# A change to a kernel

A Trainium2 kernel in Tile. Each change is traced through the code before it is run; then its result is given, and at the end why.

## The inputs

From the reference program:

~~~python
kernel_name = 'mk_seq_postln_d4_jaxref_r4_6b13e6'
~~~

The reference program's inputs, by name, type and shape:

~~~text
L0_attn_x: float32 [2, 1024, 1024]
L0_attn_Wqk_w: float32 [256, 1024]
L0_attn_Wqk_b: float32 [256]
L0_attn_Wv_w: float32 [128, 1024]
L0_attn_Wv_b: float32 [128]
L0_attn_Wo_w: float32 [1024, 128]
L0_attn_Wo_b: float32 [1024]
L0_ffn_up: float32 [16, 64, 256]
L0_ffn_down: float32 [16, 256, 64]
L0_ffn_perm: int32 [1024]
L1_attn_conv_w: float32 [3, 1024, 768]
L1_attn_conv_b: float32 [768]
L1_attn_wq: float32 [256, 16, 64]
L1_attn_bq: float32 [16, 64]
L1_attn_wk: float32 [256, 16, 64]
L1_attn_bk: float32 [16, 64]
L1_attn_wv: float32 [256, 16, 64]
L1_attn_bv: float32 [16, 64]
L1_attn_wo: float32 [16, 64, 256]
L1_attn_bo: float32 [256]
L1_attn_proj_w: float32 [256, 1024]
L1_attn_proj_b: float32 [1024]
L1_ffn_weight: float32 [1024, 1024]
L1_ffn_bias: float32 [1024]
L1_ffn_gate_w: float32 [8, 1024]
L1_ffn_in_channel_scale: float32 [8, 1024]
L1_ffn_out_channel_scale: float32 [8, 1024]
L2_attn_in_proj_w: float32 [1024, 4096]
L2_attn_conv_w: float32 [2048, 4]
L2_attn_conv_b: float32 [2048]
L2_attn_x_proj_w: float32 [96, 2048]
L2_attn_dt_proj_w: float32 [2048, 64]
L2_attn_dt_bias: float32 [2048]
L2_attn_A_log: float32 [2048, 16]
L2_attn_D_param: float32 [2048]
L2_attn_out_proj_w: float32 [1024, 2048]
L2_attn_dt_ln_w: float32 [64]
L2_attn_B_ln_w: float32 [16]
L2_attn_C_ln_w: float32 [16]
L2_ffn_w_packed: int32 [1024, 512]
L2_ffn_w_scales: float32 [1024, 8]
L2_ffn_perm: int32 [1024]
L2_ffn_bias: float32 [1024]
L3_attn_Wqkv: float32 [1024, 768]
L3_attn_bqkv: float32 [768]
L3_attn_Wo: float32 [256, 1024]
L3_attn_bo: float32 [1024]
L3_ffn_base_W: float32 [1024, 1024]
L3_ffn_base_b: float32 [1024]
L3_ffn_router_W: float32 [15, 1024]
L3_ffn_router_b: float32 [15]
L3_ffn_A: float32 [8, 16, 1024]
L3_ffn_B: float32 [8, 1024, 16]
L3_ffn_expert_map: int32 [15]
~~~

## The kernel

This version passes the check below. Parts that the changes do not touch are left out, as marked.

~~~python
import math
from contextlib import ExitStack
import concourse.bass as bass
import concourse.tile as tile
from concourse import mybir
from concourse.masks import make_identity
F = mybir.dt.float32
I = mybir.dt.int32
R = mybir.dt.float32r
AF = mybir.ActivationFunctionType
ALU = mybir.AluOpType
AX = mybir.AxisListType
PSUM = bass.MemoryType.PSUM
DRAM = bass.MemoryType.DRAM
P = 128
B = 2
S = 1024
D = 1024
NT = S // P
KD = D // P
HALF = 512
WB = 8
class Net:
    def __init__(self, ctx, tc, ins, out):
        self.tc, self.nc, self.i, self.out = tc, tc.nc, ins, out
        nc = self.nc
        self.const = ctx.enter_context(tc.tile_pool(name="const", bufs=1))
        self.wp = ctx.enter_context(tc.tile_pool(name="wp", bufs=WB))
        self.bp = ctx.enter_context(tc.tile_pool(name="bp", bufs=2))
        self.sp = ctx.enter_context(tc.tile_pool(name="sp", bufs=3))
        self.pp = ctx.enter_context(tc.tile_pool(name="pp", bufs=8, space=PSUM))
        self.dp = ctx.enter_context(tc.tile_pool(name="dp", bufs=1, space=DRAM))
# ... lines 33 to 35 left out
        self.x = c.tile([P, NT, D], F, name="x")
# ... lines 37 to 39 left out
        self.ident = c.tile([P, P], F, name="ident")
        make_identity(nc, self.ident)
# ... lines 42 to 48 left out
    def nm(self, s):
        self.count += 1
        return f"{s}_{self.count}"
    def ps(self):
        return self.pp.tile([P, HALF], F, tag="ps", name=self.nm("ps"))
    def small(self, shape, tag, dtype=F):
        return self.sp.tile(shape, dtype, tag=tag, name=self.nm(tag))
    def w(self, src=None, rows=P):
        t = self.wp.tile([P, 1024], F, tag="w", name=self.nm("w"))
        if src is not None:
            n = src.shape[-1]
            self.nc.sync.dma_start(t[:rows, :n], src)
        return t
    def param(self, pool, name, shape, dtype=F):
        t = pool.tile(shape, dtype, name=self.nm(name))
        self.nc.sync.dma_start(t, self.i[name])
        return t
    def row(self, name):
        t = self.bp.tile([P, D], F, tag="row", name=self.nm("row"))
        self.nc.sync.dma_start(t, self.i[name].partition_broadcast(P))
        return t
    def evac(self, out, in_):
        self.evacs += 1
        if self.evacs % 2:
            self.nc.vector.tensor_copy(out, in_)
        else:
            self.nc.scalar.copy(out, in_)
    def mm(self, out, pairs):
        n = len(pairs)
        for j, (lhsT, rhs) in enumerate(pairs):
            self.nc.tensor.matmul(out, lhsT, rhs, start=j == 0, stop=j == n - 1)
    def xcols(self, k, t0, n):
        return self.xT[:, k, 1 + t0 : 1 + t0 + n]
    def load_x(self, b):
        for tt in range(NT):
            self.nc.sync.dma_start(self.x[:, tt, :], self.i["x"][b, tt * P : (tt + 1) * P, :])
            self.to_xT(tt)
    def to_xT(self, tt):
        nc = self.nc
        for g in range(2):
            p = self.ps()
            for j in range(4):
                k = 4 * g + j
                nc.tensor.transpose(p[:, j * P : (j + 1) * P], self.x[:, tt, k * P : (k + 1) * P], self.ident)
            self.evac(
                self.xT[:, 4 * g : 4 * g + 4, 1 + tt * P : 1 + (tt + 1) * P],
                p.rearrange("p (k t) -> p k t", k=4),
# ... lines 96 to 101 stand in the diff
    def ln(self, tt):
        self.ln_stats(tt)
        self.ln_roots([tt])
        self.ln_scale(tt)
    def ln_stats(self, tt):
        nc = self.nc
        st = self.small([P, 2, 6], "st")
        for h in range(2):
            nc.vector.bn_stats(st[:, h, :], self.x[:, tt, h * HALF : (h + 1) * HALF])
        nc.vector.bn_aggr(self.mv[:, tt, :], st.rearrange("p a b -> p (a b)"))
    def ln_roots(self, tts):
        nc = self.nc
        v, y = [t[:, tts[0] : tts[-1] + 1, 1] for t in (self.mv, self.rs)]
        nc.vector.tensor_scalar(v, v, 1e-5, None, ALU.add)
        self.rsqrt(y, v)
    def rsqrt(self, y, v):
        nc = self.nc
        self.table()
        nc.scalar.activation(y, v, AF.Ln)
        nc.scalar.activation(y, y, AF.Exp, scale=-0.5)
        t = self.small(list(y.shape), "rsq")
        nc.vector.tensor_tensor(t, y, y, ALU.mult)
        nc.vector.tensor_tensor(t, t, v, ALU.mult)
        nc.vector.tensor_scalar(t, t, -0.5, 1.5, ALU.mult, ALU.add)
        nc.vector.tensor_tensor(y, y, t, ALU.mult)
    def ln_scale(self, tt):
        self.nc.vector.tensor_scalar(
            self.x[:, tt, :], self.x[:, tt, :], self.mv[:, tt, 0:1], self.rs[:, tt, 1:2], ALU.subtract, ALU.mult
        )
    def table(self):
        if self.other:
            self.nc.scalar.preload_act_table_set("natural_log_exp_and_others")
        self.other = False
    def softmax_rows(self, t, shape, tag):
        nc = self.nc
        p, a, n = shape
        m = self.small([p, a], tag + "m")
        nc.vector.tensor_reduce(m, t, AX.X, ALU.max)
        nc.vector.tensor_tensor(t, t, m.unsqueeze(2).to_broadcast(shape), ALU.subtract)
        nc.scalar.activation(t, t, AF.Exp)
        s = self.small([p, a], tag + "s")
        nc.vector.tensor_reduce(s, t, AX.X, ALU.add)
# ... lines 144 to 146 left out
    def l0(self, b):
# ... lines 148 to 150 left out
        row = self.row("l0_bo")
        for tt in range(NT):
# ... lines 153 to 155 left out
        xd, yd = [[self.dp.tile([D, HALF], F, name=self.nm(n)) for _ in range(2)] for n in ("xd", "yd")]
        with self.tc.tile_pool(name=self.nm("l0a"), bufs=1) as lp, self.tc.tile_pool(name=self.nm("l0b"), bufs=2) as tp:
            bias = self.param(lp, "l0_bqkv", [P, 3])
            idx = self.param(lp, "l0_perm", [P, KD], I)
            def piece(name):
                return lp.tile([P, HALF], F, tag="t", bufs=24, name=self.nm(name))
            def quad(name):
                return lp.tile([P, 4, HALF], F, tag="quad", bufs=3, name=self.nm(name))
# ... lines 164 to 176 left out
            for th in range(2):
                for s, dst in ((0, qT), (1, kT), (2, v)):
# ... lines 179 to 190 left out
                    for q in range(4):
                        nc.tensor.transpose(p[:, q * P : (q + 1) * P], st[:, q * P : (q + 1) * P], self.ident)
# ... lines 193 to 195 left out
            def maxima(th):
# ... lines 197 to 206 left out
                for n, (g, qt, kh) in enumerate(steps):
# ... lines 208 to 218 left out
                    if qt == 3 and kh:
                        p = self.ps()
                        for q in range(4):
                            nc.tensor.transpose(p[:, q * P : (q + 1) * P], nmax[g][:, q], self.ident)
                        nc.vector.tensor_tensor(qT[g][th], qT[g][th], p, ALU.add)
            def attend(th, extra):
# ... lines 225 to 235 left out
                def exps(n):
                    pts[n] = quad("pt")
                    for j, p in enumerate(pss.pop(n)):
# ... lines 239 to 249 left out
                def done(g):
# ... lines 251 to 253 left out
                    for q in range(4):
                        nc.tensor.transpose(p[:, q * P : (q + 1) * P], oT[:, q * P : (q + 1) * P], self.ident)
# ... lines 256 to 258 left out
                    on = tp.tile([P, 16, 16], F, tag="on", name=self.nm("on"))
# ... lines 260 to 282 left out
            def project(tt):
                p = self.ps()
                nc.tensor.transpose(p[:, :P], ao[:, tt, :], self.ident)
                aoT = tp.tile([P, P], F, tag="aoT", name=self.nm("aoT"))
                nc.vector.tensor_copy(aoT, p[:, :P])
                for nh in range(2):
                    p = self.ps()
                    nc.tensor.matmul(p, aoT, wo[:, nh * HALF : (nh + 1) * HALF], start=True, stop=True)
                    self.add_x(tt, nh, p)
                self.ln_stats(tt)
# ... lines 293 to 304 left out
            def blocks(th, extra):
# ... lines 306 to 310 left out
                        pss = [self.ps() for _ in range(2)]
                        for hh in range(2):
                            r = slice(64 * hh, 64 * hh + 64)
                            nc.tensor.matmul(pss[hh], up[j // 4][r, c : c + P], ts[th][j][r, :], start=True, stop=True)
                        gls[j].append(pss)
                def gelus(j):
                    gl = quad("g")
                    self.other = True
                    for m in range(2):
                        for hh in range(2):
                            nc.scalar.activation(gl[:, 2 * m + hh, :], gls[j][m][hh], AF.Gelu)
                    gls[j] = gl
                def downs(j):
                    gl = gls.pop(j)
                    po = self.ps()
                    for m in range(2):
                        for hh in range(2):
                            h = 2 * j + hh
                            nc.tensor.matmul(
                                po[64 * hh : 64 * hh + 64, :],
                                down[h // 8][:, ((h % 8) * 2 + m) * 64 : ((h % 8) * 2 + m + 1) * 64],
                                gl[:, 2 * m + hh, :],
                                start=m == 0,
                                stop=m == 1,
                            )
                    o = tp.tile([P, HALF], F, tag="o", bufs=3, name=self.nm("o"))
                    nc.vector.tensor_copy(o, po)
                    nc.gpsimd.indirect_dma_start(
                        out=yd[th][:], out_offset=bass.IndirectOffsetOnAxis(ap=idx[:, j : j + 1], axis=0), in_=o,
                        in_offset=None,
                    )
                ups(0)
                gelus(0)
                for j in range(KD):
                    if j + 1 < KD:
                        ups(j + 1)
                        gelus(j + 1)
                    downs(j)
                    for f in extra.get(j, []):
                        f()
            def back(th):
                ys = [piece("y") for _ in range(KD)]
# ... lines 353 to 367 stand in the diff
                for tt, m in zip(t4, n[:4]):
                    e.setdefault(m, []).append(lambda tt=tt: first(tt))
                e.setdefault(n[4], []).append(lambda: self.ln_roots(t4))
                for tt, m in zip(t4, n[5:]):
                    e.setdefault(m, []).append(lambda tt=tt: (self.ln_scale(tt), self.to_xT(tt)))
                return e
            def at(extra, n, f):
                extra.setdefault(n, []).append(f)
            got = {}
            with self.tc.manual_schedule():
                self.table()
                maxima(0)
                attend(0, {})
                maxima(1)
                e = line(0, project, (0, 1, 3, 4, 5, 6, 7, 8, 9))
                at(e, 9, lambda: store(0))
                at(e, 9, lambda: gather(0))
                attend(1, e)
                project(4)
                project(5)
                e = line(1, project, (-1, -1, 0, 0, 1, 1, 2, 2, 3))
                del e[-1]
                at(e, 3, lambda: store(1))
                for n in (5, 6):
                    at(e, n, lambda: gather(1, 2))
# ... lines 393 to 414 stand in the diff
            cb = self.param(lp, "l1_convb", [P, 6])
            bq = self.param(lp, "l1_bq", [P, 8])
            bk = self.param(lp, "l1_bk", [P, 8])
            bo = self.param(lp, "l1_bo", [P, 2])
            mask = lp.tile([P, P], F, name=self.nm("mask"))
            nc.gpsimd.memset(mask, 0.0)
            nc.gpsimd.affine_select(
                out=mask, in_=mask, compare_op=ALU.is_ge, fill=-1e9, base=0, pattern=[[-1, P]], channel_multiplier=1
            )
            mask4 = lp.tile([P, 4, P], R, name=self.nm("mask4"))
            nc.gpsimd.tensor_copy(mask4, mask.unsqueeze(1).to_broadcast([P, 4, P]))
            identr = lp.tile([P, P], R, name=self.nm("identr"))
# ... lines 427 to 432 stand in the diff
            cb2 = lp.tile([P, 6], F, name=self.nm("cb2"))
            nc.vector.tensor_scalar(cb2, cb, 2.0, None, ALU.mult)
            if b == 0:
                self.cvd = self.dp.tile([6, 2, P, D], F, name=self.nm("cvd"))
            def sums(eng, th, ks, outs):
                v = [
                    self.xT[:, ks, th * HALF + o : th * HALF + o + HALF].rearrange("p k (i s) -> p k i s", s=2)
                    for o in (0, 2)
                ]
                d = [v[j // 2][:, :, :, j % 2] for j in range(4)]
                for j, o in outs:
                    x, y, op = ((2, 1, ALU.add), (2, 1, ALU.subtract), (0, 2, ALU.subtract), (3, 1, ALU.subtract))[j]
                    eng.tensor_tensor(o, d[x], d[y], op)
            def moving(th, j, k):
                cs = slice(256 * (j % 2), 256 * (j % 2) + 256)
                if th == 0:
                    return (qh, kh)[j // 2][:, k, cs]
                if j // 2:
                    return self.xT[:, k, 1 + cs.start : 1 + cs.stop]
                if k == 0:
                    return u0[:, cs]
                return self.xT[:, k - 1, 1 + HALF + cs.start : 1 + HALF + cs.stop]
            def conv(th, co):
                w = {}
                def load():
                    g = [self.w(i["l1_conv"][co, 0])]
                    if b == 0 and th == 0:
                        g1, g2, t = self.w(i["l1_conv"][co, 1]), self.w(i["l1_conv"][co, 2]), self.w()
                        nc.vector.tensor_tensor(t, g[0], g2, ALU.add)
                        nc.vector.tensor_tensor(t, t, g1, ALU.add)
                        nc.vector.scalar_tensor_tensor(g1, g1, -2.0, t, ALU.mult, ALU.add)
                        for n, f in enumerate((t, g1)):
                            nc.sync.dma_start(self.cvd[co, n], f)
                        w["w"] = [t, g1, g[0], g2]
                    else:
                        es = [self.w(self.cvd[co, n]) for n in range(2)]
                        w["w"] = es + g + [self.w(i["l1_conv"][co, 2])]
                def call(j, k):
                    if k == 0 and j % 2 == 0:
                        w["p", j // 2] = self.ps()
                    nc.tensor.matmul(
                        w["p", j // 2][:, 256 * (j % 2) : 256 * (j % 2) + 256], w["w"][j][:, k * P : (k + 1) * P],
                        moving(th, j, k), start=k == 0, stop=k == KD - 1,
                    )
                    if (j, k) == (2, 1):
                        w["e"] = spool.tile([P, 256], F, tag="ce", bufs=1, name=self.nm("ce"))
                        nc.scalar.activation(w["e"], w["p", 0][:, :256], AF.Identity, bias=cb2[:, co : co + 1])
                    if (j, k) == (2, 4):
                        w["f"] = spool.tile([P, HALF], F, tag="cf", bufs=1, name=self.nm("cf"))
                        for n, op in enumerate((ALU.add, ALU.subtract)):
                            nc.vector.tensor_tensor(w["f"][:, 256 * n : 256 * n + 256], w["e"], w["p", 0][:, 256:], op)
                def last():
                    nc.vector.scalar_tensor_tensor(
                        qkv[:, co, th * HALF : (th + 1) * HALF].rearrange("p (i s) -> p s i", s=2),
                        w["f"].rearrange("p (s i) -> p s i", s=2), 0.5,
# ... lines 488 to 511 stand in the diff
                    for m in range(8):
                        p = self.ps()
                        self.mm(p, [(wt[k][:, m * P : (m + 1) * P], qkv[:, c0 + k, ts]) for k in range(2)])
                        if sc is None:
                            nc.scalar.activation(dst[:, m, :], p, AF.Identity, bias=bias[:, m : m + 1])
                        else:
                            nc.vector.tensor_scalar(dst[:, m, :], p, bias[:, m : m + 1], sc, ALU.add, ALU.mult)
                for tt in range(4):
                    for nh in range(2):
                        ns = slice(nh * HALF, (nh + 1) * HALF)
                        p = self.ps()
                        t0 = th * HALF + tt * P
                        self.mm(p, [(qkv[:, 4 + k, t0 : t0 + P], ws[4 + k][:, ns]) for k in range(2)])
                        nc.vector.tensor_tensor(vh[:, tt, ns], p, bv[:, ns], ALU.add)
            def attend(calls, per):
                units = [(tt, g) for tt in range(4) for g in range(2)]
                sc, st, pts = {}, {}, {}
                calls = list(calls)
                def other(n):
                    for f in calls[:n]:
                        f()
                    del calls[:n]
                def scores(n):
                    tt, g = units[n]
                    tk = slice(tt * P, (tt + 1) * P)
                    sc[n] = [self.ps() for _ in range(2)]
                    for par in range(2):
                        nc.tensor.matmul(
                            sc[n][par], identr, mask4.rearrange("p j k -> p (j k)"), start=True, stop=False
                        )
                    for j in range(4):
                        for par in range(2):
                            r = slice(64 * par, 64 * par + 64)
                            nc.tensor.matmul(
                                sc[n][par][:, j * P : (j + 1) * P], qh[r, 4 * g + j, tk], kh[r, 4 * g + j, tk],
                                start=False, stop=j == 3,
                            )
                def exps(n):
                    nms = []
                    for par in range(2):
                        nm = self.small([P, 4], "l1m")
                        nc.vector.tensor_reduce(
# ... lines 554 to 557 left out
                    for par in range(2):
                        s = spool.tile([P, 4, P], F, tag="s", bufs=4, name=self.nm("s"))
# ... lines 560 to 572 left out
                def turn(n):
                    pts[n] = []
                    for s, _ in st.pop(n):
                        p = self.ps()
                        for j in range(4):
                            nc.tensor.transpose(p[:, j * P : (j + 1) * P], s[:, j, :], self.ident)
                        pt = spool.tile([P, HALF], F, tag="pt", bufs=4, name=self.nm("pt"))
                        nc.vector.tensor_copy(pt, p)
                        pts[n].append(pt)
                def outputs(n):
                    tt, g = units[n]
                    po = self.ps()
                    for j in range(4):
                        for par in range(2):
                            h = 8 * g + 2 * j + par
                            nc.tensor.matmul(
                                po[64 * par : 64 * par + 64, j * P : (j + 1) * P],
                                vh[:, tt, h * 64 : (h + 1) * 64],
# ... lines 591 to 614 left out
                other(len(calls))
            o2 = {}
            def join(th, wt):
                o2[th] = spool.tile([P, 2, HALF], F, tag="o2", bufs=1, name=self.nm("o2"))
# ... lines 619 to 628 left out
            def project(tt, nh, wt):
# ... lines 630 to 638 left out
                self.add_x(tt, nh, p)
                if nh:
                    self.ln_stats(tt)
                    self.ln_roots([tt])
            def norm(tt):
                self.ln_scale(tt)
            def line(th, wt):
                calls = []
                for n in range(6):
                    if n < 4:
                        calls.append(lambda tt=4 * th + n: project(tt, 0, wt))
                    if 0 <= n - 2:
                        calls.append(lambda tt=4 * th + n - 2: self.to_xT(tt))
                    if n < 4:
                        calls.append(lambda tt=4 * th + n: project(tt, 1, wt))
                    if 0 <= n - 1 < 4:
                        calls.append(lambda tt=4 * th + n - 1: norm(tt))
                return calls
            def loads(name):
                return [self.w(i[name][k]) for k in range(2)]
            with self.tc.manual_schedule():
                self.table()
                heads(0, loads("l1_wq") + loads("l1_wk") + loads("l1_wv"))
                second = [conv(1, co) for co in range(6)]
                second[0][0]()
                calls, wo = [], []
                for co in range(6):
                    calls.append(second[co + 1][0] if co < 5 else lambda: wo.extend(loads("l1_wo")))
                    if co:
                        calls.extend(second[co][1][:2] + [second[co - 1][2]] + second[co][1][2:])
                    else:
                        calls.extend(second[co][1])
                    for tt in range(4 * co, min(4 * co + 4, NT)):
                        calls.append(lambda tt=tt: self.add_row(row, tt))
                calls.append(second[5][2])
                attend(calls, 27)
# ... lines 675 to 679 left out
                attend(line(0, wp), 2)
                join(1, wo)
                for f in line(1, wp):
                    f()
    def l1_ffn(self, b):
        nc, i = self.nc, self.i
        row = self.row("l1_fb")
        with self.tc.tile_pool(name=self.nm("l1f"), bufs=1) as lp, self.tc.tile_pool(name=self.nm("l1t"), bufs=2) as tp:
            gate = self.param(lp, "l1_gate", [P, KD, 8])
            ics = self.param(lp, "l1_ics", [8, D])
            ocs = self.param(lp, "l1_ocs", [8, D])
            ws = lp.tile([P, KD, D], R, name=self.nm("ws"))
# ... lines 692 to 696 left out
            def route(th):
# ... lines 698 to 702 left out
                for j in range(4):
                    nc.tensor.transpose(p[:, j * 8 : (j + 1) * 8], lT[:, j * P : (j + 1) * P], self.ident[:8, :8])
# ... lines 705 to 708 left out
                for j in range(4):
                    nc.tensor.transpose(p[:8, j * P : (j + 1) * P], rt[:, j, :], self.ident)
# ... lines 711 to 726 left out
            def scale_out(tt):
                for nh in range(2):
# ... lines 729 to 732 left out
                    os[tt, nh] = tp.tile([P, HALF], F, tag="os", bufs=4, name=self.nm("os"))
                    nc.scalar.copy(os[tt, nh], p)
            def product(tt, nh):
# ... lines 736 to 740 left out
                self.add_x(tt, nh, t)
                if nh:
                    self.ln_stats(tt)
                    self.ln_roots([tt])
            with self.tc.manual_schedule():
                route(0)
                for k in range(KD):
                    signs(k)
                    if k == KD - 1:
                        self.table()
# ... lines 751 to 755 left out
                for n in range(NT):
# ... lines 757 to 762 left out
                    if n >= 2:
                        self.to_xT(n - 2)
                    product(n, 1)
                    if n >= 1:
                        self.ln_scale(n - 1)
        self.to_xT(NT - 2)
        self.ln_scale(NT - 1)
        self.to_xT(NT - 1)
    def l2_attn(self, b):
        nc, i = self.nc, self.i
        NCH, N, NR = 16, 16, 64
        NF = NR + 2 * N
        SL = 8 * NCH
        with (
            self.tc.tile_pool(name=self.nm("l2a"), bufs=1) as lp,
            self.tc.tile_pool(name=self.nm("l2q"), bufs=3) as qp,
            self.tc.tile_pool(name=self.nm("l2t"), bufs=2) as tp,
        ):
# ... lines 781 to 800 left out
            def tmp(tag, bufs=2, n=HALF):
                return tp.tile([P, n], F, tag=tag, bufs=bufs, name=self.nm(tag))
            def dram(tag, shape, dtype=F):
                return [[self.dp.tile(shape, dtype, name=self.nm(tag)) for _ in range(NCH)] for _ in range(2)]
            xcd, szd, yd = [dram(t, [P, HALF]) for t in ("xcd", "szd", "yd")]
# ... lines 806 to 834 left out
            def l2_in(u, c):
                u0 = u * HALF
                p = self.ps()
                w = self.w(i["l2_in"][c])
                self.mm(p, [(w[:, k * P : (k + 1) * P], self.xcols(k, u0, HALF)) for k in range(KD)])
# ... lines 840 to 842 left out
            def l2_norm(u):
# ... lines 844 to 846 left out
                for tt in range(4):
                    nc.tensor.transpose(
                        p[:, tt * NF : (tt + 1) * NF], raw[:NF, tt * P : (tt + 1) * P], self.ident[:NF, :NF]
# ... lines 850 to 855 left out
                for j, (lo, n) in enumerate(parts):
# ... lines 857 to 861 left out
                for tt in range(4):
                    for j, (lo, n) in enumerate(parts):
# ... lines 864 to 868 left out
            def l2_spread(u, pnv):
                pT = self.ps()
                for tt in range(4):
                    nc.tensor.transpose(pT[:NF, tt * P : (tt + 1) * P], pnv[:, tt, :], self.ident)
                dbc = tp.tile([NF + 1, HALF], F, tag="dbc", bufs=2, name=self.nm("dbc"))
# ... lines 874 to 884 left out
            def l2_dt(u, c, k):
# ... lines 886 to 911 left out
                def parts():
                    hi, lo = hl[u, c] = [tp.tile([P, HALF], R, tag=t, bufs=2, name=self.nm(t)) for t in ("hi", "lo")]
# ... lines 914 to 919 left out
            def rows(k):
                u, c, q, jj = of(k)
                h = qp.tile([P, 2, HALF], F, tag="h", bufs=9, name=self.nm("h"))
# ... lines 923 to 963 left out
            def skip(u, c):
                diag[u, c] = tmp("dg", 1, P)
                nc.scalar.activation(diag[u, c], self.ident, AF.Identity, scale=dpar[:, c : c + 1])
# ... lines 967 to 971 left out
            def y_out(k, sz):
                u, c = k // SL, k % SL // 8
                nc.vector.tensor_tensor(sz, sz, py.pop((u, c)), ALU.mult)
                nc.sync.dma_start(yd[u][c][:], sz)
            def ins(u):
                def one(u, c):
                    u0 = u * HALF
                    w = {}
                    def load():
                        w["w"] = self.w(i["l2_in"][c])
                    def call(k, now):
# ... lines 983 to 985 left out
                        nc.tensor.matmul(
                            p, w["w"][:, k * P : (k + 1) * P], self.xcols(k, u0, HALF), start=k == 0, stop=k == KD - 1
                        )
                        if k == KD - 1:
# ... lines 990 to 993 left out
                            def s():
                                w["s"] = l2_silu(u, c, p)
                                self.table()
                            at(now + 3, s)
                    return load, [(call, k) for k in range(KD)]
                return [one(u, c) for c in range(NCH)]
            def xproj(u):
                def one(c2):
                    w = {}
                    def load():
                        w["x"] = self.w()
                        for n in range(2):
                            nc.sync.dma_start(w["x"][:, n * HALF : (n + 1) * HALF], xcd[u][2 * c2 + n][:])
# ... lines 1007 to 1010 left out
                    return load, [(call, n) for n in range(2)]
                return [one(c2) for c2 in range(NCH // 2)]
            def gates(u):
                zs = []
                def one(c):
                    w = {}
                    def load():
                        w["w"] = self.w(i["l2_in"][16 + c])
                    def call(k, now):
# ... lines 1020 to 1025 left out
                        if k == KD - 1:
# ... lines 1027 to 1030 left out
                            if c % 2:
                                def silu():
# ... lines 1033 to 1037 left out
                                    self.table()
                                at(now + 2, silu)
                    return load, [(call, k) for k in range(KD)]
                return [one(c) for c in range(NCH)]
            def outs(u):
                w = {}
                def load(nh, pr, c2):
                    wt = self.w(i["l2_out"][nh, c2])
                    y = self.w()[:, :HALF].rearrange("p (c t) -> p c t", c=2)
                    for cc in range(2):
                        nc.sync.dma_start(y[:, cc, :], yd[u][2 * c2 + cc][:, pr * 2 * P : (pr + 1) * 2 * P])
                    w["w", nh, pr, c2] = wt, y
                def call(nh, pr, c2, cc, t, now):
# ... lines 1051 to 1054 left out
                    last = c2 == NCH // 2 - 1 and cc == 1
                    nc.tensor.matmul(
                        p, y[:, cc, t * P : (t + 1) * P], wt[:, cc * HALF : (cc + 1) * HALF],
                        start=c2 == 0 and cc == 0, stop=last,
                    )
                    if last:
                        at(now + 1, self.add_x, 4 * u + 2 * pr + t, nh, p)
                gap = [(None,)] * 6
                return [
                    (
                        lambda v=(nh, pr, c2): load(*v),
# ... lines 1066 to 1072 left out
            with self.tc.manual_schedule():
                todo, ahead = [], []
                def take(units, lead):
                    for n, (load, calls) in enumerate(units):
                        ahead.append((len(todo) - lead, load))
                        todo.extend(calls)
# ... lines 1079 to 1086 left out
                for k in range(-BEFORE, 2 * SL + 6):
# ... lines 1088 to 1101 left out
                    def pe(last=False):
                        while batch and (last or len(batch) > n - 1):
# ... lines 1104 to 1136 left out
        return yd[1]
    def l2_dequant(self, c):
        nc, i = self.nc, self.i
        if c == 0:
            self.wq = self.dp.tile([D, D], F, name=self.nm("wq"))
        idx = self.small([P, 2], "idx", I)
        nc.sync.dma_start(idx, i["l2_perm"][:, c, :])
        sc = self.w()
        for g in range(2):
            nc.sync.dma_start(sc[64 * g : 64 * g + 64, :], i["l2_scales"][2 * c + g].partition_broadcast(64))
        pk = self.w().bitcast(I)
        nc.sync.dma_start(pk, i["l2_packed"][c * P : (c + 1) * P, :])
        for s in range(2):
            f = self.w()
            q = f.bitcast(I)
            if s == 0:
                nc.vector.tensor_scalar(q, pk, 15, None, ALU.bitwise_and)
            else:
                nc.vector.tensor_scalar(q, pk, 4, 15, ALU.logical_shift_right, ALU.bitwise_and)
            nc.vector.scalar_tensor_tensor(f, q, 8.0, sc, ALU.subtract, ALU.mult)
            nc.gpsimd.indirect_dma_start(
                out=self.wq[:],
                out_offset=bass.IndirectOffsetOnAxis(ap=idx[:, s : s + 1], axis=0),
                in_=f,
                in_offset=None,
            )
    def late(self, b, yd):
        nc, i = self.nc, self.i
        NCH, NR = 16, 15
        rows = {"l2_fb": self.row("l2_fb"), "l3_bo": self.row("l3_bo")}
        with self.tc.tile_pool(name=self.nm("l3a"), bufs=1) as lp, self.tc.tile_pool(name=self.nm("l3p"), bufs=2) as tp:
# ... lines 1168 to 1183 left out
            before = lp.tile([P, NR, NR], F, name=self.nm("before"))
# ... lines 1185 to 1191 left out
            wb = self.param(lp, "l3_B", [P, D])
            def stats(tt):
                self.ln_stats(tt)
                self.ln_roots([tt])
            def turn_x(tt, row):
                self.to_xT(tt)
                nc.gpsimd.tensor_tensor(self.x[:, tt, :], self.x[:, tt, :], row, ALU.add)
            def out_proj():
                for nh in range(2):
                    acc = [self.ps() for _ in range(4)]
                    for c2 in range(NCH // 2):
                        w = self.w(i["l2_out"][nh, c2])
                        y = self.w()
                        for cc in range(2):
                            nc.sync.dma_start(y[:, cc * HALF : (cc + 1) * HALF], yd[2 * c2 + cc][:])
# ... lines 1207 to 1216 left out
                        if nh == 0 and c2 % 2 == 1:
                            self.ln_scale(c2 // 2)
                            turn_x(c2 // 2, rows["l2_fb"])
                    for tt in range(4):
                        self.add_x(4 + tt, nh, acc[tt])
            def ffn2(wt, tt, nh):
                p = self.ps()
                self.mm(p, [(self.xcols(k, tt * P, P), wt[k][:, nh * HALF : (nh + 1) * HALF]) for k in range(KD)])
                self.add_x(tt, nh, p)
# ... lines 1226 to 1248 left out
            def exps(tt):
                th, q = tt // 4, tt % 4
                if q == 0:
                    pts[th] = lp.tile([P, NT, HALF], F, tag="pt", bufs=2, name=self.nm("pt"))
                    rinv[th] = lp.tile([P, 4], F, tag="rinv", bufs=2, name=self.nm("rinv"))
# ... lines 1254 to 1268 left out
            def turn(tt):
                th, q = tt // 4, tt % 4
                pr, sm = prs.pop(tt)
                for g in range(2):
                    p = self.ps()
                    for j in range(4):
                        kt = 4 * g + j
                        nc.tensor.transpose(p[:, j * P : (j + 1) * P], pr[:, kt * P : (kt + 1) * P], self.ident)
# ... lines 1277 to 1282 left out
            def mix(th):
                oTs[th] = tp.tile([P, 2, HALF], F, tag="oT", bufs=1, name=self.nm("oT"))
# ... lines 1285 to 1300 left out
            def route(th):
                p = self.ps()
                self.mm(p[:NR, :], [(rw[:, k, :], self.xcols(k, th * HALF, HALF)) for k in range(KD)])
                lT = tp.tile([NR, HALF], F, tag="lT", bufs=1, name=self.nm("lT"))
                nc.scalar.copy(lT, p[:NR, :])
                p = self.ps()
                for j in range(4):
                    nc.tensor.transpose(p[:, j * NR : (j + 1) * NR], lT[:, j * P : (j + 1) * P], self.ident[:NR, :NR])
# ... lines 1309 to 1329 left out
            def experts(wa, th):
                ts = slice(th * HALF, (th + 1) * HALF)
                p = self.ps()
                for j in range(4):
                    nc.tensor.transpose(p[:NR, j * P : (j + 1) * P], st[th][:, j, :], self.ident)
# ... lines 1335 to 1341 left out
            def ffn3(wt, tt, nh):
# ... lines 1343 to 1349 left out
                self.add_x(tt, nh, p)
            def done(tt):
                self.ln_scale(tt)
                nc.sync.dma_start(self.out[b, tt * P : (tt + 1) * P, :], self.x[:, tt, :])
            with self.tc.manual_schedule():
                for tt in range(4):
                    self.ln_stats(tt)
                self.ln_roots(list(range(4)))
                out_proj()
                for tt in range(4, 8):
                    self.ln_stats(tt)
                self.ln_roots(list(range(4, 8)))
                wt = [self.w(self.wq[k * P : (k + 1) * P, :]) for k in range(KD)]
                for n in range(NT):
                    if n >= 1:
                        self.ln_scale(n - 1)
# ... lines 1366 to 1368 left out
                    for tt in ((), (4,), (5,), (6, 7), (), (), (), ())[n]:
                        self.ln_scale(tt)
# ... lines 1371 to 1373 left out
                self.ln_scale(7)
# ... lines 1375 to 1384 left out
                wa = lp.tile([P, D], F, name=self.nm("wa"))
# ... lines 1386 to 1388 left out
                for n in range(1, NT + 1):
                    exps(n - 1)
                    if n >= 7:
                        self.ln_scale(n - 7)
                    if n < NT:
                        scores(n)
                    if n == 5:
                        mix(0)
                    if n >= 7:
                        turn_x(n - 7, row)
                    if n >= 6:
                        join(wo, n - 6)
                    turn(n - 1)
                self.ln_scale(2)
                join(wo, 3)
                turn_x(2, row)
                self.ln_scale(3)
                mix(1)
                turn_x(3, row)
                route(0)
                for n in range(4):
                    rank(0, n)
                for n in range(4):
                    join(wo, 4 + n)
                wt += [self.w(i["l3_fw"][k]) for k in range(6, KD)]
                experts(wa, 0)
                for n in range(NT):
                    if n >= 1:
                        self.ln_scale(n - 1)
                        nc.sync.dma_start(self.out[b, (n - 1) * P : n * P, :], self.x[:, n - 1, :])
                    ffn3(wt, n, 0)
                    if n < 2:
                        for tt in (4 + 2 * n, 5 + 2 * n):
                            self.ln_scale(tt)
                            turn_x(tt, row)
                    if n == 1:
                        route(1)
                    if n == 3:
                        experts(wa, 1)
                    ffn3(wt, n, 1)
                    stats(n)
                    if n == 1 or n == 2:
                        rank(1, 2 * n - 2)
                        rank(1, 2 * n - 1)
                done(NT - 1)
def net_kernel(tc, ins, out):
    with ExitStack() as ctx:
# ... lines 1436 to 1443 stand in the diff
    import numpy as np
    c = np.ascontiguousarray
    def rows(w, per):
        k, n = w.shape
        return c(w.reshape(k // (per * P), per, P, n).transpose(0, 2, 1, 3).reshape(-1, P, per * n))
    def cols(v):
        return c(v.reshape(-1, P).T)
    o = {"x": c(g("L0_attn_x"))}
    w = g("L0_attn_Wqk_w").reshape(P, 2, D)
    bias = g("L0_attn_Wqk_b").reshape(P, 2)
    w = [w[:, 0], w[:, 1], g("L0_attn_Wv_w")]
    o["l0_wqkv"] = np.concatenate([rows(t.T, 8) for t in w])
    o["l0_bqkv"] = np.stack([bias[:, 0], bias[:, 1], g("L0_attn_Wv_b")], 1)
    o["l0_wo"] = c(g("L0_attn_Wo_w").T)
    o["l0_bo"] = c(g("L0_attn_Wo_b"))
    o["l0_up"] = rows(g("L0_ffn_up").reshape(1024, 256), 4)
    o["l0_down"] = c(g("L0_ffn_down").reshape(2, 8, 2, P, 64).transpose(0, 3, 1, 2, 4).reshape(2, P, 1024))
    o["l0_perm"] = cols(g("L0_ffn_perm"))
    cw = g("L1_attn_conv_w").reshape(3, KD, P, 6, P)
    o["l1_conv"] = c(cw.transpose(3, 0, 2, 1, 4).reshape(6, 3, P, 1024))
    o["l1_convb"] = cols(g("L1_attn_conv_b"))
    for n in "qkv":
        o[f"l1_w{n}"] = rows(g(f"L1_attn_w{n}").reshape(256, 1024), 1)
    o["l1_bq"] = cols(g("L1_attn_bq").reshape(-1))
    o["l1_bk"] = cols(g("L1_attn_bk").reshape(-1))
    o["l1_bv"] = c(g("L1_attn_bv").reshape(-1))
    o["l1_wo"] = rows(g("L1_attn_wo").reshape(1024, 256), 4)
    o["l1_bo"] = cols(g("L1_attn_bo"))
    o["l1_proj"] = rows(g("L1_attn_proj_w"), 1)
    o["l1_projb"] = c(g("L1_attn_proj_b"))
    o["l1_fw"] = rows(g("L1_ffn_weight").T, 1)
    o["l1_fb"] = c(g("L1_ffn_bias"))
    o["l1_gate"] = rows(g("L1_ffn_gate_w").T, 8)[0].reshape(P, KD, 8)
    o["l1_ics"] = c(g("L1_ffn_in_channel_scale"))
    o["l1_ocs"] = c(g("L1_ffn_out_channel_scale"))
    w = g("L2_attn_in_proj_w").reshape(KD, P, 32, P)
    o["l2_in"] = c(w.transpose(2, 1, 0, 3).reshape(32, P, 1024))
    o["l2_convw"] = c(g("L2_attn_conv_w").reshape(16, P, 4).transpose(1, 0, 2))
    o["l2_convb"] = cols(g("L2_attn_conv_b"))
    o["l2_xp"] = rows(g("L2_attn_x_proj_w").T, 8)
    w = np.concatenate([g("L2_attn_dt_proj_w").T, np.zeros((32, 2048), np.float32), g("L2_attn_dt_bias")[None]])
    o["l2_dtw"] = c(w.reshape(97, 2, 1024).transpose(1, 0, 2))
# ... lines 1486 to 1507 left out
    o["l3_A"] = rows(g("L3_ffn_A").reshape(P, D).T, 8)[0]
# ... lines 1509 to 1511 left out
def kernel(**inputs):
# ... lines 1513 to 1521 left out
    out = nc.dram_tensor("out", (B, S, D), F, kind="ExternalOutput").ap()
# ... lines 1523 to 1526 left out
~~~

## The check

Each version is built for the chip and then run in the instruction-level simulator with its race detector on. The run must end, and the outputs must be finite and agree with the reference within bounds. A version can fail by a data race, a semaphore race, a deadlock, NaN or inf, wrong values, a read of memory that it has not written, or a refusal by the build. The simulator fills memory that was never written with NaN and refuses most reads of bytes that still belong to an earlier tile. Tile gives a tile its slot at its first write; tiles of one tag take their slots in the order in which the code first writes them, while other ready work may be reordered; a deadlock over slots is found when the kernel is built.

## Change 1, to the kernel above

~~~diff
--- before.py
+++ after.py
@@ -96,6 +96,15 @@
             )
     def add_row(self, row, tt):
         self.nc.gpsimd.tensor_tensor(self.x[:, tt, :], self.x[:, tt, :], row, ALU.add)
+    def add_y(self, tt, ys):
+        for g in range(2):
+            p = self.ps()
+            for j in range(4):
+                self.nc.tensor.transpose(
+                    p[:, j * P : (j + 1) * P], ys[4 * g + j][:, (tt % 4) * P : (tt % 4 + 1) * P], self.ident
+                )
+            self.add_x(tt, g, p)
+        self.ln_stats(tt)
     def add_x(self, tt, half, p):
         xs = self.x[:, tt, half * HALF : (half + 1) * HALF]
         self.nc.vector.tensor_tensor(xs, xs, p, ALU.add)
@@ -353,15 +362,6 @@
                 for k, t in enumerate(ys):
                     nc.sync.dma_start(t, yd[th][k * P : (k + 1) * P, :])
                 return ys
-            def add_y(tt, ys):
-                for g in range(2):
-                    p = self.ps()
-                    for j in range(4):
-                        nc.tensor.transpose(
-                            p[:, j * P : (j + 1) * P], ys[4 * g + j][:, (tt % 4) * P : (tt % 4 + 1) * P], self.ident
-                        )
-                    self.add_x(tt, g, p)
-                self.ln_stats(tt)
             def line(th, first, n):
                 t4 = [4 * th + q for q in range(4)]
                 e = {}
@@ -393,22 +393,10 @@
                 at(e, 7, lambda: gather(1, 4))
                 blocks(0, e)
                 ys = back(0)
-                e = line(0, lambda tt: add_y(tt, ys), (2, 3, 3, 4, 5, 6, 6, 7, 7))
+                e = line(0, lambda tt: self.add_y(tt, ys), (2, 3, 3, 4, 5, 6, 6, 7, 7))
                 blocks(1, e)
-                ys = back(1)
-                self.table()
-                add_y(4, ys)
-                add_y(5, ys)
-                self.ln_roots([4, 5])
-                for tt in (4, 5):
-                    add_y(tt + 2, ys)
-                    self.ln_scale(tt)
-                    self.to_xT(tt)
-        self.ln_roots([6, 7])
-        for tt in (6, 7):
-            self.ln_scale(tt)
-            self.to_xT(tt)
-    def l1_attn(self, b):
+        return yd[1]
+    def l1_attn(self, b, yd):
         nc, i = self.nc, self.i
         row = self.row("l1_projb")
         with self.tc.tile_pool(name=self.nm("l1a"), bufs=1) as lp, self.tc.tile_pool(name=self.nm("l1s"), bufs=2) as spool:
@@ -427,6 +415,7 @@
             nc.gpsimd.tensor_copy(identr, self.ident)
             bv = self.row("l1_bv")
             qkv = lp.tile([P, 6, S], F, name=self.nm("qkv"))
+            vh = lp.tile([P, 4, D], F, name=self.nm("vh"))
             qh = lp.tile([P, 8, HALF], F, name=self.nm("qh"))
             kh = lp.tile([P, 8, HALF], F, name=self.nm("kh"))
             u0 = lp.tile([P, HALF], F, name=self.nm("u0"))
@@ -488,24 +477,59 @@
                         w["p", 1].rearrange("p (s i) -> p s i", s=2), ALU.mult, ALU.add,
                     )
                 return load, [lambda j=j, k=k: call(j, k) for j in range(4) for k in range(KD)], last
-            first = conv(0, 0)
-            first[0]()
-            for j in range(4):
+            def sums0(j):
                 for g in range(2):
                     ks = slice(4 * g, 4 * g + 4)
                     sums(nc.vector, 0, ks, [(j, (qh, kh)[j // 2][:, ks, 256 * (j % 2) : 256 * (j % 2) + 256])])
+            c0, c1 = conv(0, 0), conv(0, 1)
+            with self.tc.manual_schedule():
+                c0[0]()
+                sums0(0)
+                sums0(1)
+                c1[0]()
+                ys = [t for q in range(4) for t in (vh[:, q, :HALF], vh[:, q, HALF:])]
+                for k, t in enumerate(ys):
+                    nc.sync.dma_start(t, yd[k * P : (k + 1) * P, :])
+                def calls(c, j):
+                    for f in c[1][8 * j : 8 * j + 8]:
+                        f()
+                calls(c0, 0)
+                sums0(2)
+                calls(c0, 1)
+                calls(c0, 2)
+                self.table()
+                self.add_y(4, ys)
+                self.add_y(5, ys)
+                self.ln_roots([4, 5])
+                calls(c1, 0)
+                self.ln_scale(4)
+                self.add_y(6, ys)
+                self.to_xT(4)
+                self.ln_scale(5)
+                sums0(3)
+                calls(c1, 1)
+                self.to_xT(5)
+                self.add_y(7, ys)
+                self.ln_roots([6, 7])
+                calls(c1, 2)
+                self.ln_scale(6)
+                calls(c0, 3)
+                c0[2]()
+                self.to_xT(6)
+                self.ln_scale(7)
+                calls(c1, 3)
+                self.to_xT(7)
+                c1[2]()
             for k in range(KD):
                 sums(nc.gpsimd, 1, slice(k, k + 1), [(j, moving(1, j, k).unsqueeze(1)) for j in (2, 3, 0, 1)])
-            for co in range(6):
-                load, calls, last = conv(0, co) if co else first
-                if co:
-                    load()
-                for f in calls:
+            for co in range(2, 6):
+                load, cs, last = conv(0, co)
+                load()
+                for f in cs:
                     f()
                 last()
-                if b == 0 and co < 4:
-                    self.l2_dequant(co)
-            vh = lp.tile([P, 4, D], F, name=self.nm("vh"))
+                if b == 0:
+                    self.l2_dequant(co - 2)
             def heads(th, ws):
                 ts = slice(th * HALF, (th + 1) * HALF)
                 for wt, c0, bias, dst, sc in ((ws[0:2], 0, bq, qh, 0.125), (ws[2:4], 2, bk, kh, None)):
@@ -1436,8 +1460,7 @@
         net = Net(ctx, tc, ins, out)
         for b in range(B):
             net.load_x(b)
-            net.l0(b)
-            net.l1_attn(b)
+            net.l1_attn(b, net.l0(b))
             net.l1_ffn(b)
             net.late(b, net.l2_attn(b))
 def layouts(g):
~~~

### Trace

1. The diff in order.
 - Hunk 1: `add_y` becomes a method of `Net`. It takes two `ps` banks per call, reads eight `ys` pieces, adds into `self.x[:, tt]` and calls `ln_stats`.
 - Hunk 2: the local `add_y` in `l0` goes away.
 - Hunk 3: the tail of `l0` goes away (`back(1)`, `table`, token tiles 4 to 7 through LN and `to_xT`). `l0` returns `yd[1]`, and `l1_attn` takes `yd`.
 - Hunk 4: `vh` [P, 4, D] is created earlier in `lp`, with the same size.
 - Hunk 5: `sums0(j)`, `c0`, `c1` and a `manual_schedule` block that interleaves conv 0, conv 1 and the tail. It touches tags `w` (8 slots), `ps` (8 banks), `ce` and `cf` (one buffer each), plus `qh`, `kh`, `xT`, `vh`. The remaining loop covers `co` 2 to 5 with `l2_dequant(co - 2)`.
 - Hunk 6: the caller becomes `net.l1_attn(b, net.l0(b))`.

2. The moved residual data. Do the `ys` views match what `add_y` reads? `ys = [t for q in range(4) for t in (vh[:, q, :HALF], vh[:, q, HALF:])]` gives 8 views of [P, 512]. View k receives `yd[k * P : (k + 1) * P, :]`, and yd is [1024, 512]. For tt=4, `(tt % 4) * P` selects columns 0:128, and for tt=7 columns 384:512. Each transpose is a full 128x128 in F. The scatter that writes `yd[1]` is in `downs`, inside `blocks(1, e)`, ahead of these DMAs, and Tile orders the dependency. `vh` is first written by these DMAs and rewritten by `heads` only later. Closed.

3. Does `sums0` read `xT` columns that the tail has not yet produced? For th=0, o=0 covers columns 0:512 and o=2 covers 2:514. Thus d0 is 0,2..510; d1 is 1,3..511; d2 is 2,4..512; d3 is 3,5..513. Token t sits at column 1+t, so column 512 is token 511 (tile 3) and column 513 is token 512 (tile 4). Outputs j=0, 1, 2 use d2,d1 / d2,d1 / d0,d2. Only j=3, `(3, 1, ALU.subtract)`, reaches column 513. Tiles 0 to 3 are turned by `line(0, ...)` at steps 6, 6, 7, 7 of `blocks(1, e)`. `sums0(3)` stands after `self.to_xT(4)`. The placement is right.

4. Are `qh` and `kh` filled before the matmuls? `moving(0, j, k)` reads `(qh, kh)[j // 2]` at half j%2. `calls(c0, 0)` and `calls(c0, 1)` follow `sums0(0)` and `sums0(1)`; `calls(c0, 2)` follows `sums0(2)`; `calls(c1, 1)` needs only `sums0(1)`; `calls(c0, 3)` and `calls(c1, 3)` come after `sums0(3)`. Every read has its writer earlier.

5. Tag `w`. With b=0, `load` takes g[0], g1, g2 and t, so four slots. c0 and c1 together hold eight, and `WB = 8`. No other `self.w` stands between `c1[0]()` and `c1[2]()`. With b=1 each load takes 2 + 1 + 1 = 4 tiles, again eight in all. The load of `co` 2 comes after both finish. It fits exactly.

6. Tag `ps`, 8 banks. c0 holds p0 from `calls(c0, 0)` and p1 from `calls(c0, 2)`. c1 holds p0 from `calls(c1, 0)` and p1 from `calls(c1, 2)`. That is at most four long-lived banks; `add_y` and `to_xT` take two short-lived ones each, whose readers directly follow. If banks were handed out strictly in rotation, a long-lived c0 p1 could matter: after its first write come add_y(4) 2, add_y(5) 2, c1 p0 1, add_y(6) 2, which makes 7, and then to_xT(4). Slots are described as coming from a free pool, so rotation does not bind. With a free pool the count stays below 8.

7. Accumulation groups. Each p tile takes two groups, j even in columns 0:256 and j odd in 256:512. They run one after another: j=0 finishes its eight k before j=1 starts. The start flag of j=1 clears written-bits of the bank, not its data, as the Trainium skill's page on PSUM states, and j=0 adds no more. c0's j=3 follows its j=2 with other banks in between. Closed.

8. Tag `ce`, `bufs=1`. c0 writes `w["e"]` at (2, 1) and reads it at (2, 4) in the two `tensor_tensor`. c1 writes its own at (2, 1) inside `calls(c1, 2)`. All c0 readers were issued before that. Closed.

9. Tag `cf`: `w["f"] = spool.tile([P, HALF], F, tag="cf", bufs=1, ...)`. c0 first writes it at (2, 4), within `calls(c0, 2)`. Where is its last reader? It is in `last()`, which takes `w["f"].rearrange(...)` on VectorE, and that is `c0[2]()`. The order in the new block is:
 - `calls(c0, 2)`: c0's f takes the only `cf` slot.
 - tail work, `calls(c1, 0)`, `calls(c1, 1)`.
 - `calls(c1, 2)`: at (2, 4) c1's f is first written by `nc.vector.tensor_tensor(w["f"][:, 0:256], ...)`.
 - `ln_scale(6)`, `calls(c0, 3)`.
 - `c0[2]()`: VectorE reads c0's f.
 So c1's f needs the slot while c0's f has a reader still to come.

10. Can that be resolved at run time? The first write of c1's f waits for the release of c0's f, and that release waits for `c0[2]()`. Both are VectorE instructions, and the block is under `self.tc.manual_schedule()`, so VectorE receives them in code order. The Trainium skill gives VectorE's queue as strict FIFO. `c0[2]()` therefore sits behind the instruction that waits for it. TensorE could reach `calls(c0, 3)`, since `kh` was filled by `sums0(3)`, but this does not help: the cycle is within VectorE alone.

11. Does the old order or the second pass have this shape? The old loop ran all calls of one co and then `last()` before the next co. The second pass uses `second[co][1][:2] + [second[co - 1][2]] + second[co][1][2:]`, which puts the previous `last` after two calls, long before the next (2, 4). Only the new block lets two `f` tiles overlap, and the diff leaves `bufs=1` as it was.

12. Remaining places. `l2_dequant(co - 2)` still gives 0 to 3. The rows `l1_projb` and `l1_bv` fill the two `row` buffers as before. LN order holds: `ln_roots([4, 5])` precedes `ln_scale(4)` and `ln_scale(5)`, and `ln_roots([6, 7])` follows both stats. The gpsimd `sums` for th=1 follows `to_xT(7)` and all th=0 sums.

13. Weighing: data flow, columns, `w` slots and banks hold. The `cf` slot does not: one buffer, two overlapping lifetimes, and the releasing read behind the waiting write on one in-order engine. This occurs already for b=0, on every schedule that keeps the written order, and should surface when the kernel is built as a slot deadlock.

Verdict before the run: it deadlocks (chance of passing: 3 in 100).

### Result

The version deadlocked.

~~~text
DeadlockException: Deadlock detected!
Tile row_1123_4611 (needed by I-4612, InstDMACopy from kernel.py::68) is waiting for a slot of tag 'row' of pool 'bp' (bufs=2); all of that tag's slots are held by row_606_2240, row_616_2265.
Tile cf_657_2480 (needed by I-2481, InstTensorTensor from kernel.py::472) is waiting for a slot of tag 'cf' of pool 'l1s_608' (bufs=1); all of that tag's slots are held by cf_635_2340.
Tile w_679_2641 (needed by I-2642, InstTensorTensor from kernel.py::450) is waiting for a slot of tag 'w' of pool 'wp' (bufs=8); all of that tag's slots are held by w_630_2297, w_662_2563, w_663_2565, w_664_2567, w_665_2569, w_676_2635, w_677_2637, w_678_2639.
If the tiles on a line above must be live at the same time, raise bufs= for their tag or give some of them another tag.
  line 1546, in kernel: with tile.TileContext(nc) as tc:
~~~

## Trying a fix

Steps 9 and 10 found this fault: cf_657_2480 is c1's f, waiting at I-2481 for the sole cf slot, held by cf_635_2340, c0's f. The w and row lines follow from it. `c0[2]()` can be put before `calls(c1, 2)`; reordering needs no space, unlike a second buffer.

~~~diff
--- before.py
+++ after.py
@@ -512,8 +512,8 @@
                 self.add_y(7, ys)
                 self.ln_roots([6, 7])
-                calls(c1, 2)
                 self.ln_scale(6)
                 calls(c0, 3)
                 c0[2]()
+                calls(c1, 2)
                 self.to_xT(6)
                 self.ln_scale(7)
~~~

VectorE now meets c0's last read of `cf` before c1's first write, and `calls(c0, 3)` still follows `sums0(3)`. Conv 0 finishes and frees its second bank before c1 takes its own, so banks peak lower; `w` stays at eight and no space is added. `calls(c1, 3)` still follows `calls(c1, 2)`. What remains is a second fault that the deadlock hid, in left-out lines or across the new block's boundary, which looks unlikely. Chance of passing: 90 in 100.

The patched version passed the check.

The pass confirms that reading conv 0's `cf` tile before conv 1 writes its own ends the deadlock; it was not run on a chip, and the room for a second buffer was not tested. The patch cures the fault for the check. It gives up only the overlap of the two `cf` lifetimes, with `calls(c1, 2)` now behind `calls(c0, 3)`. "Banks peak lower" holds for the long-lived banks, three to two; the short-lived banks of `add_y(6)`, `to_xT(4)`, `to_xT(5)` and `add_y(7)` come on top of two long-lived ones in both orders.

## Why change 1 failed

A tile's slot is taken at its first write, as the check states, and with `bufs=1` the previous tile's last reader must be able to run before that write. That the block holds code order is inferred from `self.tc.manual_schedule()`. Before the change, the plain loop protected these lines: it ran `last()` of one `co` before any call of the next.

On a chip. The build stops while the instructions are being ordered, so no program exists and nothing reaches a chip.

The trace in hindsight. The forecast before the first run was right. Step 9 decided it, by listing c0's `f` from write to last read and finding c1's first write between them; step 10 closed the cycle on VectorE. Step 10 rests on an inference about `manual_schedule`, which the message and the passing reorder both fit. Step 6 relied on a free pool for the banks; no `ps` tile was reported and the patched version passed. Its "at most four" long-lived banks is loose: c0's first bank is last read before c1's first begins, leaving three. Step 5's eight `w` tiles fit, since the `w` line of the message includes tiles of later loads.

To carry over. When two calls of a helper that used to run one after the other are interleaved, count for each tag inside it the tiles that are live at once. Where they outnumber its `bufs`, as two do with one buffer, check that the last reader of the tile that must give up its slot can run before the first write of the tile that takes it, above all where both sit on one in-order engine.
